# One message-passing layer over 50000 nodes and 25000 edges

A Trainium2 kernel in raw Bass, and a series of changes to it. Each change is traced through the code, then its result is given.

The first block runs 49 steps of 512 edges: the Pool queue gathers both end rows of each edge, VectorE and ScalarE normalise the gathered rows and 1024 nodes per step, and TensorE transposes them and computes the messages, kept in `msgs`. It also computes each node's first update product and x plus h plus the output bias, which DMAs store in `hu_d` and `xh_d`, and a table of the edge tiles that reach each group. The second block runs 98 groups of 512 nodes, summing messages in PSUM with one-hot matmuls over a high and a low part of every message, then applying the second update weights. Buffers are reused by slot or half, the loops are unrolled by 4 or 8, and counted semaphores order every engine and DMA.

## The inputs

The reference program's inputs, by name, type and shape:

~~~text
x: float32 [50000, 128]
src: int32 [25000]
dst: int32 [25000]
edge_attr_32: float32 [25000, 32]
L0_gnn_Wm1: float32 [288, 128]
L0_gnn_bm1: float32 [128]
L0_gnn_Wm2: float32 [128, 128]
L0_gnn_bm2: float32 [128]
L0_gnn_Wu1: float32 [256, 128]
L0_gnn_bu1: float32 [128]
L0_gnn_Wu2: float32 [128, 128]
L0_gnn_bu2: float32 [128]
~~~

## The kernel

This version passes the check below.

~~~python
from contextlib import ExitStack
import numpy as np
import concourse.bass as bass
from concourse import mybir
F32 = mybir.dt.float32
F32R = mybir.dt.float32r
I32 = mybir.dt.int32
ALU = mybir.AluOpType
ACT = mybir.ActivationFunctionType
AX_X = mybir.AxisListType.X
P = 128
N, E, D, DE = 50000, 25000, 128, 32
W = 4 * P
STEPS = -(-E // W)
ET = 4 * STEPS
SPARE = 3
GROUPS = -(-N // W)
LAST = N - W
NEW = (GROUPS - 1) * W
EPS = 1e-5
STAT = 12
TABLE = 18
assert GROUPS == 2 * STEPS and (NEW - LAST) % 4 == 0
def run_steps(eng, total, first, last, unroll, body):
    first, last = -(-first // unroll) * unroll, last // unroll * unroll
    for s in range(first):
        body(s, s % unroll, s // unroll)
    with eng.Fori(first // unroll, last // unroll) as use:
        for slot in range(unroll):
            body(use * unroll + slot, slot, use)
    for s in range(last, total):
        body(s, s % unroll, s // unroll)
def at_least(s, k):
    return not isinstance(s, int) or s >= k
def below(s, k):
    return not isinstance(s, int) or s < k
def build(nc, x, ends, dst_rows, dst_cols, edge_t, wm1, bm1, wm2, bm2, wu1, bu1, wu2, bu2, out):
    with ExitStack() as ctx:
        def sb(name, shape, dt=F32, on=ctx):
            return on.enter_context(nc.sbuf_tensor(name, shape, dt))
        def ps(name, shape, dt=F32):
            return ctx.enter_context(nc.psum_tensor(name, shape, dt))
        def sem(name):
            return ctx.enter_context(nc.semaphore(name))
        hu_d = nc.dram_tensor("hu_scratch", (GROUPS, P, W), F32).ap()
        xh_d = nc.dram_tensor("xh_scratch", (GROUPS, P, W), F32).ap()
        ext_d = nc.dram_tensor("extremes_scratch", (2, ET), F32).ap()
        rng_d = nc.dram_tensor("ranges_scratch", (GROUPS, 2), I32).ap()
        w_src, w_dst, w_msg = sb("w_src", [P, D]), sb("w_dst", [P, D]), sb("w_msg", [P, D])
        w_edge = sb("w_edge", [DE, D])
        w_uh, w_ua, w_out = sb("w_uh", [P, D]), sb("w_ua", [P, D]), sb("w_out", [P, D])
        b_m1, b_m2, b_u1 = sb("b_m1", [P, 1]), sb("b_m2", [P, 1]), sb("b_u1", [P, 1])
        b_out = sb("b_out", [P, W])
        dst_f = sb("dst_f", [P, ET + SPARE])
        node = sb("node", [P, W])
        minus_base = sb("minus_base", [P, GROUPS])
        ranges = sb("ranges", [1, GROUPS * 2], I32)
        msgs = sb("msgs", [P, ET + SPARE, D])
        hu_i, xh_i = sb("hu_i", [P, 4, W]), sb("xh_i", [P, 4, W])
        ht = sb("ht", [P, 2, 4, W])
        xh_o = sb("xh_o", [P, 2, 2, W])
        banks = [ps(f"bank{i}", [P, W]) for i in range(8)]
        s_w = sem("weights_loaded")
        s_idx = sem("indices_loaded")
        s_cst = sem("constants_made")
        s_pre = sem("table_steps")
        s_ext = sem("extremes_moved")
        s_rng = sem("ranges_moved")
        s_xn = [sem(f"nodes_loaded{i}") for i in range(4)]
        s_xg = [sem(f"ends_gathered{i}") for i in range(4)]
        s_cp = sem("ends_copied")
        s_stat = sem("stat")
        s_sd = sem("sd_ready")
        s_zv = sem("z_by_vector")
        s_za = sem("z_by_scalar")
        s_xs, s_xh = sem("x_and_h_summed"), sem("xh_ready")
        s_tr = sem("transposed")
        s_ht = sem("ht_ready")
        s_hus, s_hu = sem("wh_summed"), sem("wh_ready")
        s_m1, s_m2, s_msg = sem("m1_summed"), sem("m2_summed"), sem("msg_summed")
        s_m1t, s_m2t, s_msgs = sem("m1t_ready"), sem("m2t_ready"), sem("msgs_ready")
        s_sto = [sem(f"scratch_stored{i}") for i in range(2)]
        s_ldh = [sem(f"hu_loaded{i}") for i in range(4)]
        s_ldx = [sem(f"xh_loaded{i}") for i in range(4)]
        s_hot, s_hot_x = sem("onehots_ready"), sem("more_onehots_ready")
        s_hi, s_hi_x = sem("high_parts_ready"), sem("more_high_parts_ready")
        s_lo, s_lo_x = sem("low_parts_ready"), sem("more_low_parts_ready")
        s_used = [sem(f"further_tiles_used{i}") for i in range(2)]
        s_agg = sem("u_summed")
        s_pre_u = sem("pre_u_ready")
        s_ut = sem("u_ready")
        s_o = sem("out_summed")
        s_fin = sem("out_ready")
        s_out = [sem(f"out_stored{i}") for i in range(4)]
        def load_hu(sp, g, slot):
            sp.dma_start(hu_i[:, slot, :], hu_d[g]).then_inc(s_ldh[slot], 16)
        def load_xh(sp, g, slot):
            sp.dma_start(xh_i[:, slot, :], xh_d[g]).then_inc(s_ldx[slot], 16)
        with ExitStack() as one:
            ident = sb("ident", [P, P], on=one)
            ends_all = sb("ends_all", [P, STEPS, 8], I32, on=one)
            ends_now = sb("ends_now", [P, 8, 8], I32, on=one)
            dst_i = sb("dst_i", [P, ET + SPARE], I32, on=one)
            minus_i = sb("minus_i", [P, GROUPS], I32, on=one)
            rows_i = sb("rows_i", [ET // 2, 2, P], I32, on=one)
            ext = sb("ext", [ET // 2, 2, 2], on=one)
            base_i = sb("base_i", [GROUPS, 1], I32, on=one)
            first, last = sb("first", [GROUPS, 1], on=one), sb("last", [GROUPS, 1], on=one)
            lo_f, hi_f = sb("lo_f", [GROUPS, 1], on=one), sb("hi_f", [GROUPS, 1], on=one)
            rng_i = sb("rng_i", [GROUPS, 2], I32, on=one)
            xg = sb("xg", [P, 4, 8, D], on=one)
            xn = sb("xn", [P, 4, 8, D], on=one)
            zn = sb("zn", [P, 2, 8, D], on=one)
            edge = sb("edge", [DE, 4, W], on=one)
            bn = sb("bn", [P, 2, 16, 6], on=one)
            pair, diff = sb("pair", [P, 16, 2], on=one), sb("diff", [P, 16], on=one)
            sq, var, sd = (sb(n, [P, 16], on=one) for n in ("sq", "var", "sd"))
            veps, r0, r1, r2 = (sb(n, [P, 16], on=one) for n in ("veps", "r0", "r1", "r2"))
            mean, rstd, shift = (sb(n, [P, 2, 16], on=one) for n in ("mean", "rstd", "shift"))
            m1t, m2t = sb("m1t", [P, W], on=one), sb("m2t", [P, W], on=one)
            spare = zn[:, 0, :, :].rearrange("p t d -> p (t d)")
            ext_all = spare[:, 0:2 * ET].rearrange("p (a k) -> p a k", a=2)
            up_f, down_f = spare[:, 2 * ET:3 * ET], spare[:, 3 * ET:4 * ET]
            spare = zn[:, 1, :, :].rearrange("p t d -> p (t d)")[0:GROUPS]
            reaches, hit = spare[:, 0:ET], spare[:, ET:2 * ET]
            ahead, behind = spare[:, 2 * ET:3 * ET], spare[:, 3 * ET:4 * ET]
            rows_f = xh_o[0:ET // 2, 0, 0, 0:2 * P].rearrange("q (k e) -> q k e", k=2)
            node_i = xh_o[:, 0, 1, :].bitcast(I32)
            up_i, down_i = xh_o[:, 1, 0, 0:ET].bitcast(I32), xh_o[:, 1, 0, ET:2 * ET].bitcast(I32)
            p_tr, (p_m1, p_m2, p_msg, p_hu) = banks[0:4], banks[4:8]
            def sync_1(sp):
                sp.dma_start(ends_all[:], ends).then_inc(s_idx, 16)
                sp.dma_start(rows_i[:], dst_rows).then_inc(s_ext, 16)
                def load_nodes(s, slot):
                    if below(s, STEPS - 1):
                        sp.dma_start(xn[:, slot].rearrange("p (h j) d -> p h (j d)", h=2),
                                     x[bass.ds(s * 2 * W, 2 * W), :].rearrange("(h p j) d -> p h (j d)", h=2, p=P)
                                     ).then_inc(s_xn[slot], 16)
                    else:
                        for h, row in enumerate((s * 2 * W, LAST)):
                            sp.dma_start(xn[:, slot, 4 * h:4 * h + 4],
                                         x[row:row + W, :].rearrange("(p j) d -> p j d", p=P)).then_inc(s_xn[slot], 16)
                    sp.dma_start(edge[:, slot], edge_t[:, bass.ds(s * W, W)]).then_inc(s_xn[slot], 16)
                load_nodes(0, 0)
                sp.dma_start(dst_i[:], dst_cols).then_inc(s_ext, 16)
                sp.dma_start(b_m1[:], bm1).then_inc(s_w, 16)
                sp.dma_start(b_m2[:], bm2).then_inc(s_w, 16)
                sp.dma_start(b_u1[:], bu1).then_inc(s_w, 16)
                sp.wait_ge(s_pre, 3)
                for a in range(2):
                    sp.dma_start(ext_d[a].rearrange("(q k) -> q k", k=2), ext[:, a, :]).then_inc(s_ext, 16)
                load_nodes(1, 1)
                sp.wait_ge(s_ext, 64)
                for a in range(2):
                    sp.dma_start(ext_all[:, a, :], ext_d[a].partition_broadcast(P)).then_inc(s_ext, 16)
                for to, of in ((w_src, wm1[0:D]), (w_dst, wm1[D:2 * D]), (w_edge, wm1[2 * D:2 * D + DE]), (w_msg, wm2),
                               (w_ua, wu1[D:2 * D])):
                    sp.dma_start(to[:], of).then_inc(s_w, 16)
                load_nodes(2, 2)
                load_nodes(3, 3)
                for to, of in ((w_uh, wu1[0:D]), (w_out, wu2), (b_out, bu2)):
                    sp.dma_start(to[:], of).then_inc(s_w, 16)
                sp.wait_ge(s_pre, TABLE)
                sp.dma_start(rng_d, rng_i[:]).then_inc(s_rng, 16)
                sp.wait_ge(s_rng, 16)
                sp.dma_start(ranges[:], rng_d.rearrange("(o g) c -> o (g c)", o=1)).then_inc(s_rng, 16)
                def body(s, slot, use):
                    if not below(s, STEPS - 1) and below(s, STEPS + 1):
                        for g in range(2 * (s - STEPS + 1), 2 * (s - STEPS + 2)):
                            load_hu(sp, g, g)
                            load_xh(sp, g, g)
                    if below(s, STEPS - 1) and at_least(s, 3):
                        sp.wait_ge(s_xh, 2 * (s - 2))
                        sp.wait_ge(s_m1, s - 2)
                        load_nodes(s + 1, (slot + 1) % 4)
                    if at_least(s, 3):
                        to, half = bass.ds(2 * (s - 3), 2), (slot + 1) % 2
                        sp.wait_ge(s_ht, 4 * (s - 2))
                        sp.wait_ge(s_hu, 2 * (s - 2))
                        sp.dma_start(hu_d[to].rearrange("g p f -> p g f"), ht[:, half, 2:4]).then_inc(s_sto[half], 16)
                        sp.wait_ge(s_xh, 2 * (s - 2))
                        sp.dma_start(xh_d[to].rearrange("g p f -> p g f"), xh_o[:, half]).then_inc(s_sto[half], 16)
                run_steps(sp, STEPS + 3, 4, STEPS - 2, 4, body)
                sp.wait_ge(s_rng, 32)
            def gpsimd_1(pool):
                pool.iota(base_i[:], [[0, 1]], base=0, channel_multiplier=W).then_inc(s_cst, 1)
                pool.iota(up_i, [[1, ET]], base=1, channel_multiplier=0).then_inc(s_cst, 1)
                pool.iota(down_i, [[-1, ET]], base=ET, channel_multiplier=0).then_inc(s_cst, 1)
                pool.iota(node_i, [[1, 4], [4, P]], base=0, channel_multiplier=0).then_inc(s_cst, 1)
                pool.iota(minus_i[:], [[-W, GROUPS]], base=0, channel_multiplier=0).then_inc(s_cst, 1)
                pool.memset(ident[:], 0.0).then_inc(s_cst, 1)
                pool.memset(msgs[:, ET:, :], 0.0).then_inc(s_cst, 1)
                pool.wait_ge(s_idx, 16)
                pool.tensor_copy(ends_now[:, 0:4], ends_all[:, 0:4, :]).then_inc(s_cp, 1)
                pool.wait_ge(s_cp, 1)
                def body(s, slot8, use8):
                    slot = slot8 % 4
                    if slot % 2 == 1 and at_least(s, 3):
                        pool.wait_ge(s_tr, 4 * (s - 2) - 2)
                        pool.wait_ge(s_cp, 4 * use8 + (slot8 + 1) // 2)
                        if at_least(s, 5):
                            pool.wait_ge(s_xg[slot - 1], 128 * (2 * use8 + slot8 // 4))
                            pool.wait_ge(s_xg[slot], 128 * (2 * use8 + slot8 // 4))
                    if slot % 2 == 1 and below(s, STEPS - 3):
                        n = 2 if below(s, STEPS - 4) else 1
                        to = (slot8 + 3) % 8
                        pool.tensor_copy(ends_now[:, to:to + n], ends_all[:, bass.ds(s + 3, n), :]).then_inc(s_cp, 1)
                    for t in range(8):
                        pool.indirect_dma_start(
                            xg[:, slot, t, :], None, x,
                            bass.IndirectOffsetOnAxis(ap=ends_now[:, slot8, t:t + 1], axis=0)).then_inc(s_xg[slot], 16)
                    if not at_least(s, 1):
                        pool.wait_ge(s_cst, 6)
                        pool.affine_select(out=ident[:], in_=ident[:], compare_op=ALU.not_equal, fill=1.0, base=0,
                                           pattern=[[-1, P]], channel_multiplier=1).then_inc(s_cst, 1)
                run_steps(pool, STEPS, 8, STEPS - 4, 8, body)
            def start_table(dve, did):
                dve.wait_ge(s_ext, 32)
                did(dve.tensor_copy(rows_f, rows_i[:]))
                did(dve.tensor_reduce(ext[:, 0, :], rows_f, AX_X, ALU.min), False)
                did(dve.tensor_reduce(ext[:, 1, :], rows_f, AX_X, ALU.max), False)
                did(dve.tensor_copy(dst_f[:], dst_i[:]), False)
                dve.wait_ge(s_cst, 5)
                did(dve.tensor_copy(node[:], node_i), False)
                did(dve.tensor_copy(minus_base[:], minus_i[:]), False)
                did(dve.tensor_copy(up_f, up_i), False)
                did(dve.tensor_copy(down_f, down_i))
                did(dve.memset(minus_base[:, GROUPS - 1:GROUPS], -float(LAST)), False)
                did(dve.tensor_scalar(first[:], base_i[:], float(LAST), None, ALU.min), False)
                did(dve.tensor_scalar(last[:], base_i[:], float(LAST), float(W - 1), ALU.min, ALU.add))
            def finish_table(dve, did):
                dve.wait_ge(s_ext, 96)
                did(dve.tensor_scalar(reaches, ext_all[0:GROUPS, 1, :], first[:], None, ALU.is_ge))
                did(dve.scalar_tensor_tensor(out=hit, in0=ext_all[0:GROUPS, 0, :], scalar=last[:],
                                             in1=reaches, op0=ALU.is_le, op1=ALU.mult))
                dve.tensor_tensor(ahead, hit, up_f[0:GROUPS], ALU.mult)
                did(dve.tensor_tensor(behind, hit, down_f[0:GROUPS], ALU.mult))
                dve.tensor_reduce(hi_f[:], ahead, AX_X, ALU.max)
                did(dve.tensor_reduce(lo_f[:], behind, AX_X, ALU.max))
                did(dve.tensor_scalar(r0[0:GROUPS, 0:1], lo_f[:], 2.0, None, ALU.max))
                dve.tensor_scalar(rng_i[:, 0:1], r0[0:GROUPS, 0:1], -1.0, float(ET), ALU.mult, ALU.add)
                did(dve.tensor_scalar(r1[0:GROUPS, 0:1], r0[0:GROUPS, 0:1], -1.0, float(ET + 2), ALU.mult, ALU.add))
                did(dve.tensor_tensor(rng_i[:, 1:2], r1[0:GROUPS, 0:1], hi_f[:], ALU.max))
            VECTOR_TILES = 9
            assert 8 < VECTOR_TILES < 12
            def vector_1(dve):
                steps = [0]
                def did(ins, wait=True):
                    steps[0] += 1
                    ins.then_inc(s_pre, 1)
                    if wait:
                        dve.wait_ge(s_pre, steps[0])
                start_table(dve, did)
                def stat_of_nodes(s, slot, t):
                    dve.bn_stats(bn[:, slot % 2, 8 + t, :], xn[:, slot, t, :])
                def stat_of_ends(s, slot, use):
                    dve.wait_ge(s_xg[slot], 128 * use + 128)
                    for t in range(8):
                        ins = dve.bn_stats(bn[:, slot % 2, t, :], xg[:, slot, t, :])
                    ins.then_inc(s_stat, 1)
                def statistics(s, slot, between):
                    half = slot % 2
                    if at_least(s, 2):
                        dve.wait_ge(s_za, 2 * (s - 1))
                        dve.wait_ge(s_zv, 3 * (s - 1))
                    dve.wait_ge(s_stat, STAT * s + 1)
                    dve.tensor_tensor(pair[:], bn[:, half, :, 1:3], bn[:, half, :, 4:6], ALU.add).then_inc(s_stat, 1)
                    dve.tensor_tensor(diff[:], bn[:, half, :, 1], bn[:, half, :, 4], ALU.subtract).then_inc(s_stat, 1)
                    between(0)
                    dve.wait_ge(s_stat, STAT * s + 3)
                    dve.scalar_tensor_tensor(out=sq[:], in0=diff[:], scalar=0.25, in1=diff[:], op0=ALU.mult,
                                             op1=ALU.mult).then_inc(s_stat, 1)
                    dve.tensor_scalar(mean[:, half], pair[:, :, 0], 0.5, None, ALU.mult).then_inc(s_stat, 1)
                    between(1)
                    dve.wait_ge(s_stat, STAT * s + 5)
                    dve.scalar_tensor_tensor(out=var[:], in0=pair[:, :, 1], scalar=1.0 / D, in1=sq[:], op0=ALU.mult,
                                             op1=ALU.add).then_inc(s_stat, 1)
                    between(2)
                    dve.wait_ge(s_stat, STAT * s + 6)
                    dve.tensor_scalar(veps[:], var[:], EPS, None, ALU.add).then_inc(s_stat, 1)
                    for i in range(3, 6):
                        between(i)
                    dve.wait_ge(s_sd, s + 1)
                    dve.reciprocal(r0[:], sd[:]).then_inc(s_stat, 1)
                    between(6)
                    dve.wait_ge(s_stat, STAT * s + 8)
                    dve.scalar_tensor_tensor(out=r1[:], in0=r0[:], scalar=-0.5, in1=r0[:], op0=ALU.mult,
                                             op1=ALU.mult).then_inc(s_stat, 1)
                    between(7)
                    dve.wait_ge(s_stat, STAT * s + 9)
                    dve.tensor_tensor(r2[:], r1[:], veps[:], ALU.mult).then_inc(s_stat, 1)
                    between(8)
                    dve.wait_ge(s_stat, STAT * s + 10)
                    dve.scalar_tensor_tensor(out=rstd[:, half], in0=r2[:], scalar=1.5, in1=r0[:], op0=ALU.add,
                                             op1=ALU.mult).then_inc(s_stat, 1)
                    between(9)
                    dve.wait_ge(s_stat, STAT * s + 11)
                    dve.scalar_tensor_tensor(out=shift[:, half], in0=mean[:, half], scalar=-1.0, in1=rstd[:, half], op0=ALU.mult,
                                             op1=ALU.mult).then_inc(s_stat, 1)
                    between(10)
                    between(11)
                def x_plus_h(s, slot, h):
                    half = slot % 2
                    dve.scalar_tensor_tensor(
                        out=xh_o[:, half, h, :].rearrange("p (j d) -> p j d", j=4), in0=zn[:, half, 4 * h:4 * h + 4, :],
                        scalar=0.0, in1=xn[:, slot, 4 * h:4 * h + 4, :], op0=ALU.max, op1=ALU.add).then_inc(s_xs, 1)
                def add_b_out(s, slot, h):
                    dve.wait_ge(s_xs, 2 * s + h + 1)
                    dve.tensor_tensor(xh_o[:, slot % 2, h, :], xh_o[:, slot % 2, h, :], b_out[:], ALU.add
                                      ).then_inc(s_xh, 1)
                def normalise(s, slot):
                    if at_least(s, 2):
                        dve.wait_ge(s_tr, 4 * (s - 1))
                        dve.wait_ge(s_xs, 2 * (s - 1))
                    for t in range(VECTOR_TILES):
                        if t < 8:
                            of = to = xg[:, slot, t, :]
                        else:
                            of, to = xn[:, slot, t - 8, :], zn[:, slot % 2, t - 8, :]
                        ins = dve.tensor_scalar(to, of, mean[:, slot % 2, t:t + 1], rstd[:, slot % 2, t:t + 1],
                                                ALU.subtract, ALU.mult)
                        if t in (3, 7, VECTOR_TILES - 1):
                            ins.then_inc(s_zv, 1)
                def body(s, slot, use):
                    prev, prev2 = (slot - 1) % 4, (slot - 2) % 4
                    if below(s, STEPS):
                        dve.wait_ge(s_xn[slot], 32 * use + 32 + (0 if below(s, STEPS - 1) else 16))
                    def between(i):
                        if i < 8 and below(s, STEPS):
                            stat_of_nodes(s, slot, i)
                        if i == 8 and at_least(s, 2):
                            dve.wait_ge(s_za, 2 * (s - 1))
                            dve.wait_ge(s_zv, 3 * (s - 1))
                            if at_least(s, 4):
                                dve.wait_ge(s_sto[slot % 2], 64 * use + (32 if slot >= 2 else 0) - 32)
                        if i in (8, 9) and at_least(s, 2):
                            x_plus_h(s - 2, prev2, i - 8)
                        if i >= 10 and at_least(s, 2):
                            if not at_least(s, 3):
                                dve.wait_ge(s_w, 16 * 11)
                            add_b_out(s - 2, prev2, i - 10)
                    if at_least(s, 1) and below(s, STEPS + 1):
                        statistics(s - 1, prev, between)
                        normalise(s - 1, prev)
                    else:
                        for i in range(12):
                            between(i)
                    if not at_least(s, 1):
                        finish_table(dve, did)
                        assert steps[0] == TABLE
                    if below(s, STEPS):
                        stat_of_ends(s, slot, use)
                run_steps(dve, STEPS + 2, 4, STEPS - 1, 4, body)
            def scalar_1(act):
                act.wait_ge(s_w, 16 * 11)
                def body(s, slot, use):
                    has_norm = at_least(s, 1) and below(s, STEPS + 1)
                    has_msg = at_least(s, 2)
                    prev = (slot - 1) % 4
                    def normalise(tiles):
                        for t in tiles:
                            ins = act.activation(zn[:, prev % 2, t - 8, :], xn[:, prev, t - 8, :], ACT.Identity,
                                                 bias=shift[:, prev % 2, t:t + 1], scale=rstd[:, prev % 2, t:t + 1])
                        ins.then_inc(s_za, 1)
                    def relu(qs):
                        for q in qs:
                            act.wait_ge(s_tr, 4 * (s - 1) + q + 1)
                            act.activation(ht[:, prev % 2, q, :], p_tr[q][:], ACT.Relu).then_inc(s_ht, 1)
                    def w_h(s, half, n):
                        act.wait_ge(s_hus, 2 * s + n + 1)
                        act.activation(ht[:, half, 2 + n, :], p_hu[:], ACT.Identity, bias=b_u1[:]).then_inc(s_hu, 1)
                    if has_norm:
                        act.wait_ge(s_stat, STAT * (s - 1) + 7)
                        act.activation(sd[:], veps[:], ACT.Sqrt).then_inc(s_sd, 1)
                    if at_least(s, 3):
                        w_h(s - 3, (slot - 3) % 2, 1)
                    if has_msg:
                        act.wait_ge(s_m1, s - 1)
                        act.activation(m1t[:], p_m1[:], ACT.Relu, bias=b_m1[:]).then_inc(s_m1t, 1)
                        w_h(s - 2, slot % 2, 0)
                    if has_norm:
                        act.wait_ge(s_stat, STAT * (s - 1) + 12)
                        normalise(range(VECTOR_TILES, 12))
                    if has_msg:
                        act.wait_ge(s_m2, s - 1)
                        act.activation(m2t[:], p_m2[:], ACT.Relu, bias=b_m2[:]).then_inc(s_m2t, 1)
                    if has_norm:
                        normalise(range(12, 16))
                    if has_norm:
                        relu(range(2))
                    if has_msg:
                        act.wait_ge(s_msg, s - 1)
                        act.activation(msgs[:, bass.ds(4 * (s - 2), 4), :], p_msg[:].rearrange("p (j d) -> p j d", j=4),
                                       ACT.Copy).then_inc(s_msgs, 1)
                    if has_norm:
                        if at_least(s, 3):
                            act.wait_ge(s_sto[prev % 2], 64 * use + (-32, 0, 0, 32)[slot])
                        relu(range(2, 4))
                    if not below(s, STEPS + 1):
                        w_h(s - 2, slot % 2, 1)
                run_steps(act, STEPS + 2, 4, STEPS - 1, 4, body)
            def tensor_1(pe):
                pe.wait_ge(s_w, 16 * 11)
                pe.wait_ge(s_cst, 8)
                def transposes(s, slot, qs):
                    for q in qs:
                        pe.wait_ge(s_zv, 3 * s + min(q, 2) + 1)
                        if q >= 2:
                            pe.wait_ge(s_za, 2 * s + q - 1)
                        if at_least(s, 1):
                            pe.wait_ge(s_ht, 4 * (s - 1) + q + 1)
                        for j in range(4):
                            of = xg[:, slot, 4 * q + j, :] if q < 2 else zn[:, slot % 2, 4 * (q - 2) + j, :]
                            ins = pe.transpose(p_tr[q][:, j * P:(j + 1) * P], of, ident[:])
                        ins.then_inc(s_tr, 1)
                def w_h(s, slot, n):
                    pe.wait_ge(s_ht, 4 * s + 3 + n)
                    if n or at_least(s, 1):
                        pe.wait_ge(s_hu, 2 * s + n)
                    pe.matmul(p_hu[:], w_uh[:], ht[:, slot % 2, 2 + n, :], start=True, stop=True).then_inc(s_hus, 1)
                def messages(s, slot, use, part):
                    if part == 0:
                        pe.wait_ge(s_ht, 4 * s + 2)
                        pe.wait_ge(s_xn[slot], 32 * use + 32 + (0 if below(s, STEPS - 1) else 16))
                        if at_least(s, 1):
                            pe.wait_ge(s_m1t, s)
                        pe.matmul(p_m1[:], w_src[:], ht[:, slot % 2, 0, :], start=True, stop=False)
                        pe.matmul(p_m1[:], w_dst[:], ht[:, slot % 2, 1, :], start=False, stop=False)
                        pe.matmul(p_m1[:], w_edge[:], edge[:, slot, :], start=False, stop=True).then_inc(s_m1, 1)
                        w_h(s, slot, 0)
                    if part == 1:
                        pe.wait_ge(s_m1t, s + 1)
                        pe.matmul(p_m2[:], w_msg[:], m1t[:], start=True, stop=True).then_inc(s_m2, 1)
                        w_h(s, slot, 1)
                    if part == 2:
                        pe.wait_ge(s_m2t, s + 1)
                        if at_least(s, 1):
                            pe.wait_ge(s_msgs, s)
                        for j in range(4):
                            ins = pe.matmul(p_msg[:, j * D:(j + 1) * D], m2t[:, j * P:(j + 1) * P], w_ua[:],
                                            start=True, stop=True)
                        ins.then_inc(s_msg, 1)
                def body(s, slot, use):
                    prev, prev2 = (slot - 1) % 4, (slot - 2) % 4
                    for part, qs in enumerate(((), (0, 1), (2, 3))):
                        if at_least(s, 2):
                            messages(s - 2, prev2, use - (slot < 2), part)
                        if at_least(s, 1) and below(s, STEPS + 1):
                            transposes(s - 1, prev, qs)
                run_steps(pe, STEPS + 2, 4, STEPS - 1, 4, body)
            with nc.Block() as block:
                block.sync(sync_1)
                block.gpsimd(gpsimd_1)
                block.vector(vector_1)
                block.scalar(scalar_1)
                block.tensor(tensor_1)
        with ExitStack() as two:
            hot = sb("hot", [P, 16, W], F32R, on=two)
            high, low = sb("high", [P, 16, D], F32R, on=two), sb("low", [P, 16, D], F32R, on=two)
            u_t = sb("u_t", [P, 2, W], on=two)
            out_o = xh_o[:].rearrange("p a b w -> p (a b) w")
            p_agg, p_out = banks[0:4], banks[4:8]
            def sync_2(sp):
                for half in range(2):
                    sp.wait_ge(s_sto[half], 32 * ((STEPS + 1 - half) // 2))
                def store(g, slot):
                    sp.wait_ge(s_fin, g + 1)
                    if below(g, GROUPS - 1):
                        rows, of = out[bass.ds(g * W, W), :], out_o[:, slot, :]
                    else:
                        rows, of = out[NEW:N, :], out_o[(NEW - LAST) // 4:P, slot, :]
                    sp.dma_start(rows.rearrange("(p j) d -> p (j d)", j=4), of).then_inc(s_out[slot], 16)
                def body(g, slot, use):
                    if at_least(g, 3) and below(g, GROUPS - 1):
                        sp.wait_ge(s_ut, g - 2)
                        load_hu(sp, g + 1, (slot + 1) % 4)
                    if below(g, GROUPS) and at_least(g, 4):
                        sp.wait_ge(s_fin, g - 3)
                        load_xh(sp, g, slot)
                    if at_least(g, 4):
                        store(g - 4, slot)
                run_steps(sp, GROUPS + 4, 4, GROUPS, 4, body)
                for slot in range(4):
                    sp.wait_ge(s_out[slot], 16 * len(range(slot, GROUPS, 4)))
            class EdgeTiles:
                def __init__(self, eng, name):
                    self.eng = eng
                    self.regs = [eng.alloc_register(f"{name}_range{i}") for i in range(8)]
                    self.count = eng.alloc_register(f"{name}_count")
                    eng.reg_mov(self.count, 0)
                    self.in_pair = [eng.alloc_register(f"{name}_in_pair{i}") for i in range(2)]
                    for count in self.in_pair:
                        eng.reg_mov(count, 1)
                def up_to(self):
                    self.eng.reg_add(self.count, self.count, 1)
                    return self.eng.snap(self.count, min_val=1, max_val=GROUPS * ET)
                def wait_for_slot(self, pair):
                    count = self.in_pair[pair]
                    self.eng.wait_ge(s_used[pair], self.eng.snap(count, min_val=1, max_val=GROUPS * ET))
                    self.eng.reg_add(count, count, 1)
                def visit(self, g, slot, regular, more):
                    eng = self.eng
                    if slot == 0:
                        n = 8 if below(g, GROUPS - 3) else 2 * (GROUPS - g)
                        eng.load(self.regs[0:n], ranges[0:1, bass.ds(g * 2, n)])
                    lo = eng.snap(self.regs[2 * slot], min_val=0, max_val=ET - 2)
                    hi = eng.snap(self.regs[2 * slot + 1], min_val=2, max_val=ET)
                    regular(lo, 2 * slot, 0)
                    with eng.If(hi > lo + 2):
                        more(lo + 2, 8 + slot, None)
                        with eng.If(hi > lo + 3):
                            with eng.Fori(lo + 3, hi, 4) as k:
                                more(k, 12, 0)
                                more(k + 1, 13, 0)
                                with eng.If(hi > k + 2):
                                    more(k + 2, 14, 1)
                                    more(k + 3, 15, 1)
                    regular(lo + 1, 2 * slot + 1, 1)
            def gpsimd_2(pool):
                tiles = EdgeTiles(pool, "pool")
                def body(g, slot, use):
                    def part(k, at):
                        return pool.tensor_tensor(low[:, at, :], msgs[:, k, :], high[:, at, :].bitcast(F32), ALU.subtract)
                    def regular(k, at, n):
                        pool.wait_ge(s_hi, 2 * g + n + 1)
                        part(k, at).then_inc(s_lo, 1)
                    def more(k, at, pair):
                        pool.wait_ge(s_hi_x, tiles.up_to())
                        part(k, at).then_inc(s_lo_x, 1)
                    tiles.visit(g, slot, regular, more)
                run_steps(pool, GROUPS, 4, GROUPS, 4, body)
            def vector_2(dve):
                tiles = EdgeTiles(dve, "dve")
                def onehots(g, slot):
                    def onehot(k, at):
                        return dve.tensor_scalar(hot[:, at, :], node[:], dst_f[:, bass.ds(k, 1)],
                                                 minus_base[:, bass.ds(g, 1)], ALU.subtract, ALU.is_equal)
                    def regular(k, at, n):
                        onehot(k, at).then_inc(s_hot, 1)
                    def more(k, at, pair):
                        if pair is not None:
                            tiles.wait_for_slot(pair)
                        tiles.up_to()
                        onehot(k, at).then_inc(s_hot_x, 1)
                    if at_least(g, 4):
                        dve.wait_ge(s_agg, g - 3)
                    tiles.visit(g, slot, regular, more)
                def add_w_h(g, slot, use):
                    dve.wait_ge(s_agg, g + 1)
                    dve.wait_ge(s_ldh[slot], 16 * use + 16)
                    dve.tensor_tensor(hu_i[:, slot, :], p_agg[slot][:], hu_i[:, slot, :], ALU.add).then_inc(s_pre_u, 1)
                def finish(g, slot, use):
                    dve.wait_ge(s_o, g + 1)
                    dve.wait_ge(s_ldx[slot], 16 * use + 16)
                    if at_least(g, 4):
                        dve.wait_ge(s_out[slot], 16 * use)
                    elif not at_least(g, 1):
                        for half in range(2):
                            dve.wait_ge(s_sto[half], 32 * ((STEPS + 1 - half) // 2))
                    dve.tensor_tensor(out_o[:, slot, :], p_out[slot][:], xh_i[:, slot, :], ALU.add).then_inc(s_fin, 1)
                def body(g, slot, use):
                    if below(g, GROUPS):
                        onehots(g, slot)
                    if at_least(g, 2) and below(g, GROUPS + 2):
                        add_w_h(g - 2, (slot - 2) % 4, use - (slot < 2))
                    if at_least(g, 4):
                        finish(g - 4, slot, use - 1)
                run_steps(dve, GROUPS + 4, 8, GROUPS, 4, body)
            def scalar_2(act):
                tiles = EdgeTiles(act, "act")
                def high_parts(g, slot):
                    def part(k, at):
                        return act.activation(high[:, at, :], msgs[:, k, :], ACT.Copy)
                    def regular(k, at, n):
                        part(k, at).then_inc(s_hi, 1)
                    def more(k, at, pair):
                        if pair is not None:
                            tiles.wait_for_slot(pair)
                        tiles.up_to()
                        part(k, at).then_inc(s_hi_x, 1)
                    if at_least(g, 4):
                        act.wait_ge(s_agg, g - 3)
                    tiles.visit(g, slot, regular, more)
                def u_of(g, slot):
                    act.wait_ge(s_pre_u, g + 1)
                    if at_least(g, 2):
                        act.wait_ge(s_o, g - 1)
                    act.activation(u_t[:, slot % 2, :], hu_i[:, slot, :], ACT.Relu).then_inc(s_ut, 1)
                def body(g, slot, use):
                    if below(g, GROUPS):
                        high_parts(g, slot)
                    if at_least(g, 2):
                        u_of(g - 2, (slot - 2) % 4)
                run_steps(act, GROUPS + 2, 4, GROUPS, 4, body)
            def tensor_2(pe):
                tiles = EdgeTiles(pe, "pe")
                for pair in range(2):
                    pe.matmul(p_out[0][:, 0:D], w_out[:], w_out[:], start=True, stop=True).then_inc(s_used[pair], 2)
                def sums(g, slot):
                    to = p_agg[slot][:]
                    def add(at, stop, start=False):
                        pe.matmul(to, low[:, at, :], hot[:, at, :], start=start, stop=False, skip_group_check=True)
                        return pe.matmul(to, high[:, at, :], hot[:, at, :], start=False, stop=stop,
                                         skip_group_check=True)
                    def regular(k, at, n):
                        pe.wait_ge(s_hot, 2 * g + n + 1)
                        pe.wait_ge(s_lo, 2 * g + n + 1)
                        ins = add(at, n == 1, n == 0)
                        if n == 1:
                            ins.then_inc(s_agg, 1)
                    def more(k, at, pair):
                        count = tiles.up_to()
                        pe.wait_ge(s_hot_x, count)
                        pe.wait_ge(s_lo_x, count)
                        ins = add(at, False)
                        if pair is not None:
                            ins.then_inc(s_used[pair], 1)
                    if at_least(g, 4):
                        pe.wait_ge(s_pre_u, g - 3)
                    tiles.visit(g, slot, regular, more)
                def outs(g, slot):
                    to = p_out[slot]
                    if at_least(g, 4):
                        pe.wait_ge(s_fin, g - 3)
                    pe.wait_ge(s_ut, g + 1)
                    for j in range(4):
                        ins = pe.matmul(to[:, j * D:(j + 1) * D], u_t[:, slot % 2, j * P:(j + 1) * P],
                                        w_out[:], start=True, stop=True)
                    ins.then_inc(s_o, 1)
                def body(g, slot, use):
                    if at_least(g, 3):
                        outs(g - 3, (slot - 3) % 4)
                    if below(g, GROUPS):
                        sums(g, slot)
                run_steps(pe, GROUPS + 3, 8, GROUPS, 4, body)
            with nc.Block() as block:
                block.sync(sync_2)
                block.gpsimd(gpsimd_2)
                block.vector(vector_2)
                block.scalar(scalar_2)
                block.tensor(tensor_2)
def kernel(**inputs):
    import concourse.bacc as bacc
    from concourse.bass_utils import run_bass_kernel_spmd
    src, dst = np.asarray(inputs["src"]), np.asarray(inputs["dst"])
    pad = ET * P - E
    both = np.stack([np.pad(a, (0, pad)).reshape(STEPS, 4, P) for a in (src, dst)], 1)
    ends = both.reshape(STEPS, 8, P).transpose(2, 0, 1)
    dst_rows = np.pad(dst, (0, pad), mode="edge").reshape(ET // 2, 2, P)
    dst_cols = np.pad(dst, (0, pad + SPARE * P), constant_values=-1).reshape(ET + SPARE, P).T
    edge_t = np.pad(np.asarray(inputs["edge_attr_32"]), ((0, pad), (0, 0))).T
    def get(name):
        return np.asarray(inputs["L0_gnn_" + name])
    arrays = {
        "x": np.asarray(inputs["x"]), "ends": ends, "dst_rows": dst_rows, "dst_cols": dst_cols, "edge_t": edge_t,
        "wm1": get("Wm1"), "bm1": get("bm1").reshape(D, 1), "wm2": get("Wm2"), "bm2": get("bm2").reshape(D, 1),
        "wu1": get("Wu1"), "bu1": get("bu1").reshape(D, 1), "wu2": get("Wu2"),
        "bu2": np.broadcast_to(get("bu2"), (P, 4, D)).reshape(P, W),
    }
    arrays = {k + "_in": np.ascontiguousarray(v) for k, v in arrays.items()}
    nc = bacc.Bacc("TRN2", target_bir_lowering=False, num_devices=1)
    args = [nc.dram_tensor(k, v.shape, mybir.dt.from_np(v.dtype), kind="ExternalInput").ap() for k, v in arrays.items()]
    out = nc.dram_tensor("out", (N, D), F32, kind="ExternalOutput").ap()
    build(nc, *args, out)
    return run_bass_kernel_spmd(nc, [arrays], core_ids=[0]).results[0]["out"]
~~~

## The check

Each version is built for the chip and then run in the instruction-level simulator with its race detector on. The run must end, and the outputs must be finite and agree with the reference within bounds. A version can fail by a data race (a PSUM bank conflict among them), a semaphore race, a deadlock, NaN or inf, wrong values, a read of memory that it has not written, or a refusal by the build. The simulator fills memory that was never written with NaN and refuses most reads of bytes that still belong to an earlier tile.

## Change 1, to the kernel above

This one passes the check and is taken as given; a later change starts from it.

~~~diff
--- before.py
+++ after.py
@@ -82,7 +82,9 @@
         s_sto = [sem(f"scratch_stored{i}") for i in range(2)]
         s_ldh = [sem(f"hu_loaded{i}") for i in range(4)]
         s_ldx = [sem(f"xh_loaded{i}") for i in range(4)]
-        s_hot, s_hot_x = sem("onehots_ready"), sem("more_onehots_ready")
+        s_hot, s_hot_x = sem("first_onehots_ready"), sem("more_onehots_ready")
+        s_hot_a, s_hot_v = sem("last_onehots_by_scalar"), sem("last_onehots_by_vector")
+        s_rel, s_dist, s_one = sem("places_in_group_ready"), sem("distances_ready"), sem("ones_made")
         s_hi, s_hi_x = sem("high_parts_ready"), sem("more_high_parts_ready")
         s_lo, s_lo_x = sem("low_parts_ready"), sem("more_low_parts_ready")
         s_used = [sem(f"further_tiles_used{i}") for i in range(2)]
~~~

## Change 2, on top of change 1

~~~diff
--- before.py
+++ after.py
@@ -460,6 +460,8 @@
             hot = sb("hot", [P, 16, W], F32R, on=two)
             high, low = sb("high", [P, 16, D], F32R, on=two), sb("low", [P, 16, D], F32R, on=two)
             u_t = sb("u_t", [P, 2, W], on=two)
+            place, ones = sb("place", [P, 4], on=two), sb("ones", [P, 1], on=two)
+            dist = sb("dist", [P, W], on=two)
             out_o = xh_o[:].rearrange("p a b w -> p (a b) w")
             p_agg, p_out = banks[0:4], banks[4:8]
             def sync_2(sp):
@@ -500,13 +502,15 @@
                     count = self.in_pair[pair]
                     self.eng.wait_ge(s_used[pair], self.eng.snap(count, min_val=1, max_val=GROUPS * ET))
                     self.eng.reg_add(count, count, 1)
-                def visit(self, g, slot, regular, more):
+                def visit(self, g, slot, regular, more, before=None):
                     eng = self.eng
                     if slot == 0:
                         n = 8 if below(g, GROUPS - 3) else 2 * (GROUPS - g)
                         eng.load(self.regs[0:n], ranges[0:1, bass.ds(g * 2, n)])
                     lo = eng.snap(self.regs[2 * slot], min_val=0, max_val=ET - 2)
                     hi = eng.snap(self.regs[2 * slot + 1], min_val=2, max_val=ET)
+                    if before is not None:
+                        before(lo + 1)
                     regular(lo, 2 * slot, 0)
                     with eng.If(hi > lo + 2):
                         more(lo + 2, 8 + slot, None)
@@ -529,7 +533,15 @@
                     def more(k, at, pair):
                         pool.wait_ge(s_hi_x, tiles.up_to())
                         part(k, at).then_inc(s_lo_x, 1)
-                    tiles.visit(g, slot, regular, more)
+                    def place_of(k):
+                        if slot < 3:
+                            if at_least(g, 4):
+                                pool.wait_ge(s_dist, 3 * use + slot - 2)
+                            pool.tensor_tensor(place[:, slot:slot + 1], dst_f[:, bass.ds(k, 1)],
+                                               minus_base[:, bass.ds(g, 1)], ALU.add).then_inc(s_rel, 1)
+                    if not at_least(g, 1):
+                        pool.memset(ones[:], 1.0).then_inc(s_one, 1)
+                    tiles.visit(g, slot, regular, more, place_of)
                 run_steps(pool, GROUPS, 4, GROUPS, 4, body)
             def vector_2(dve):
                 tiles = EdgeTiles(dve, "dve")
@@ -538,7 +550,10 @@
                         return dve.tensor_scalar(hot[:, at, :], node[:], dst_f[:, bass.ds(k, 1)],
                                                  minus_base[:, bass.ds(g, 1)], ALU.subtract, ALU.is_equal)
                     def regular(k, at, n):
-                        onehot(k, at).then_inc(s_hot, 1)
+                        if n == 0:
+                            onehot(k, at).then_inc(s_hot, 1)
+                        elif slot == 3:
+                            onehot(k, at).then_inc(s_hot_v, 1)
                     def more(k, at, pair):
                         if pair is not None:
                             tiles.wait_for_slot(pair)
@@ -570,11 +585,24 @@
                 run_steps(dve, GROUPS + 4, 8, GROUPS, 4, body)
             def scalar_2(act):
                 tiles = EdgeTiles(act, "act")
-                def high_parts(g, slot):
+                def high_parts(g, slot, use):
                     def part(k, at):
                         return act.activation(high[:, at, :], msgs[:, k, :], ACT.Copy)
                     def regular(k, at, n):
+                        count = 3 * use + slot + 1
+                        if n == 1 and slot < 3:
+                            act.wait_ge(s_rel, count)
+                            if at_least(g, 1):
+                                act.wait_ge(s_hot_a, count - 1)
+                            act.activation(dist[:], node[:], ACT.Abs, bias=place[:, slot:slot + 1], scale=-1.0
+                                           ).then_inc(s_dist, 1)
                         part(k, at).then_inc(s_hi, 1)
+                        if n == 1 and slot < 3:
+                            act.wait_ge(s_dist, count)
+                            if not at_least(g, 1):
+                                act.wait_ge(s_one, 1)
+                            act.activation(hot[:, at, :], dist[:], ACT.Relu, bias=ones[:], scale=-1.0
+                                           ).then_inc(s_hot_a, 1)
                     def more(k, at, pair):
                         if pair is not None:
                             tiles.wait_for_slot(pair)
@@ -590,7 +618,7 @@
                     act.activation(u_t[:, slot % 2, :], hu_i[:, slot, :], ACT.Relu).then_inc(s_ut, 1)
                 def body(g, slot, use):
                     if below(g, GROUPS):
-                        high_parts(g, slot)
+                        high_parts(g, slot, use)
                     if at_least(g, 2):
                         u_of(g - 2, (slot - 2) % 4)
                 run_steps(act, GROUPS + 2, 4, GROUPS, 4, body)
@@ -598,14 +626,19 @@
                 tiles = EdgeTiles(pe, "pe")
                 for pair in range(2):
                     pe.matmul(p_out[0][:, 0:D], w_out[:], w_out[:], start=True, stop=True).then_inc(s_used[pair], 2)
-                def sums(g, slot):
+                def sums(g, slot, use):
                     to = p_agg[slot][:]
                     def add(at, stop, start=False):
                         pe.matmul(to, low[:, at, :], hot[:, at, :], start=start, stop=False, skip_group_check=True)
                         return pe.matmul(to, high[:, at, :], hot[:, at, :], start=False, stop=stop,
                                          skip_group_check=True)
                     def regular(k, at, n):
-                        pe.wait_ge(s_hot, 2 * g + n + 1)
+                        if n == 0:
+                            pe.wait_ge(s_hot, g + 1)
+                        elif slot < 3:
+                            pe.wait_ge(s_hot_a, 3 * use + slot + 1)
+                        else:
+                            pe.wait_ge(s_hot_v, use + 1)
                         pe.wait_ge(s_lo, 2 * g + n + 1)
                         ins = add(at, n == 1, n == 0)
                         if n == 1:
@@ -633,7 +666,7 @@
                     if at_least(g, 3):
                         outs(g - 3, (slot - 3) % 4)
                     if below(g, GROUPS):
-                        sums(g, slot)
+                        sums(g, slot, use)
                 run_steps(pe, GROUPS + 3, 8, GROUPS, 4, body)
             with nc.Block() as block:
                 block.sync(sync_2)
~~~

The change has scalar_2 build the last regular one-hot of slots 0 to 2, as Relu(1 - |place - node|), from a place that gpsimd_2 computes. Two things are to be checked: whether the counts on s_rel, s_dist and s_hot_a keep place and dist from being overwritten before their last read, and whether the formula gives is_equal's exact zeros and ones, padded edges included.

In group g = 4·use + slot with slot below 3, `place_of` raises `s_rel` to 3·use + slot + 1, the `count` ScalarE waits for before the Abs. Before rewriting a column Pool waits `s_dist` at `3 * use + slot - 2`, three lower: the Abs of group g − 4, that column's last reader. `dist` is one buffer; the Relu waits `s_dist` at `count`, and the next Abs waits `s_hot_a` at `count - 1`, the preceding Relu. `place_of` precedes Pool's `s_hi` waits in `visit`, so no circle forms. `tensor_2` waits g + 1 on `s_hot`, 3·use + slot + 1 on `s_hot_a` or use + 1 on `s_hot_v`, each its single writer's count. ScalarE rewrites `hot` only behind `act.wait_ge(s_agg, g - 3)`.

`place` is dst minus the group's base and `node` runs from 0 to 511, all integers far below 2^24, so fp32 holds them exactly. Equality gives distance 0 and Relu(1) = 1; any other pair gives a distance of 1 or more and Relu yields 0. A padded `dst_f` of -1 gives a place of -1 or less, hence zero everywhere.

Verdict: it passes the check.

Result: the version passed the check.

## Change 3, to the kernel above

~~~diff
--- before.py
+++ after.py
@@ -369,6 +369,13 @@
                     def w_h(s, half, n):
                         act.wait_ge(s_hus, 2 * s + n + 1)
                         act.activation(ht[:, half, 2 + n, :], p_hu[:], ACT.Identity, bias=b_u1[:]).then_inc(s_hu, 1)
+                    def store(s, half):
+                        to = bass.ds(2 * s, 2)
+                        act.wait_ge(s_ht, 4 * (s + 1))
+                        act.wait_ge(s_hu, 2 * (s + 1))
+                        act.dma_start(hu_d[to].rearrange("g p f -> p g f"), ht[:, half, 2:4]).then_inc(s_sto[half], 16)
+                        act.wait_ge(s_xh, 2 * (s + 1))
+                        act.dma_start(xh_d[to].rearrange("g p f -> p g f"), xh_o[:, half]).then_inc(s_sto[half], 16)
                     if has_norm:
                         act.wait_ge(s_stat, STAT * (s - 1) + 7)
                         act.activation(sd[:], veps[:], ACT.Sqrt).then_inc(s_sd, 1)
@@ -381,6 +388,8 @@
                     if has_norm:
                         act.wait_ge(s_stat, STAT * (s - 1) + 12)
                         normalise(range(VECTOR_TILES, 12))
+                    if at_least(s, 3):
+                        store(s - 3, (slot + 1) % 2)
                     if has_msg:
                         act.wait_ge(s_m2, s - 1)
                         act.activation(m2t[:], p_m2[:], ACT.Relu, bias=b_m2[:]).then_inc(s_m2t, 1)
~~~

The change gives scalar_1 a store function that issues DMAs from ht and xh_o to hu_d and xh_d and increments s_sto, leaving sync_1 as it was. Two things are to be checked: whether every wait on s_sto implies that all stores reading the half to be overwritten have finished, and whether all DMA writes to one block of hu_d or xh_d are ordered.

Each step but the last now puts four DMAs on one `s_sto[half]`, two from `sync_1` and two from `store`. A half gains 64 per step where the waits are written for 32. At s = 3 ScalarE's wait, `64 * use + (-32, 0, 0, 32)[slot]` = 32, can be met by SP's two stores while ScalarE's own DMA still reads `ht[:, 0, 2:4]`, which `relu(range(2, 4))` then overwrites. That is one fault, but this wait stands after the `store` call in the same body, and VectorE's first one is in step 4.

At s = 3 `sync_1` has `to` = blocks 0 and 1 and half 0, and `store(s - 3, (slot + 1) % 2)` is `store(0, 0)`. Both wait for `s_ht` at 4 and `s_hu` at 2, then write `hu_d[0:2]`, one on SP's queue and one on ScalarE's. Neither waits for the other's completion, and the Trainium skill's "DMA: Bandwidth & Descriptors" leaves only a completion semaphore as order. The two writes of `hu_d` race. Both are meant to write the same bytes, but the doubled count is a fault even so.

Verdict: it fails with a data race.

Result: the version failed with a data race.

~~~text
RaceCondition: Single-core race (core 0)
WRITE(hu_scratch) without proper synchronization with prior op WRITE(hu_scratch) that updates scratch_stored0 to 16, but this WRITE only waited on scratch_stored0 >= 0. Both are SDMA packets (numbered per (queue, engine) ring, over the whole run, in the order their producers registered them): prior is packets on HWDGE queue of SP (qSPDynamicHW) engines 0,1,2,3,4,5,6,7,8,9,10,11,12,13,14,15 (#30 on engine 0); current is packets on HWDGE queue of Activation (qActDynamicHW) engines 0,1,2,3,4,5,6,7,8,9,10,11,12,13,14,15 (#0 on engine 0): different DMA queues, and nothing but a waited semaphore ord [cut]
[cut]
~~~

## Change 4, to the kernel above

~~~diff
--- before.py
+++ after.py
@@ -73,7 +73,7 @@
         s_sd = sem("sd_ready")
         s_zv = sem("z_by_vector")
         s_za = sem("z_by_scalar")
-        s_xs, s_xh = sem("x_and_h_summed"), sem("xh_ready")
+        s_xh = sem("xh_ready")
         s_tr = sem("transposed")
         s_ht = sem("ht_ready")
         s_hus, s_hu = sem("wh_summed"), sem("wh_ready")
@@ -89,6 +89,7 @@
         s_agg = sem("u_summed")
         s_pre_u = sem("pre_u_ready")
         s_ut = sem("u_ready")
+        s_sel, s_bias, s_bias_lo = sem("row_sel_steps"), sem("bias_rows_made"), sem("bias_low_made")
         s_o = sem("out_summed")
         s_fin = sem("out_ready")
         s_out = [sem(f"out_stored{i}") for i in range(4)]
@@ -297,21 +298,16 @@
                     dve.wait_ge(s_stat, STAT * s + 11)
                     dve.scalar_tensor_tensor(out=shift[:, half], in0=mean[:, half], scalar=-1.0, in1=rstd[:, half], op0=ALU.mult,
                                              op1=ALU.mult).then_inc(s_stat, 1)
-                    between(10)
-                    between(11)
-                def x_plus_h(s, slot, h):
-                    half = slot % 2
-                    dve.scalar_tensor_tensor(
-                        out=xh_o[:, half, h, :].rearrange("p (j d) -> p j d", j=4), in0=zn[:, half, 4 * h:4 * h + 4, :],
-                        scalar=0.0, in1=xn[:, slot, 4 * h:4 * h + 4, :], op0=ALU.max, op1=ALU.add).then_inc(s_xs, 1)
-                def add_b_out(s, slot, h):
-                    dve.wait_ge(s_xs, 2 * s + h + 1)
-                    dve.tensor_tensor(xh_o[:, slot % 2, h, :], xh_o[:, slot % 2, h, :], b_out[:], ALU.add
-                                      ).then_inc(s_xh, 1)
+                def x_plus_h(s, slot, t):
+                    to = xh_o[:, slot % 2, t // 4, (t % 4) * D:(t % 4 + 1) * D]
+                    ins = dve.scalar_tensor_tensor(out=to, in0=zn[:, slot % 2, t, :], scalar=0.0, in1=xn[:, slot, t, :],
+                                                   op0=ALU.max, op1=ALU.add)
+                    if t % 4 == 3:
+                        ins.then_inc(s_xh, 1)
                 def normalise(s, slot):
                     if at_least(s, 2):
                         dve.wait_ge(s_tr, 4 * (s - 1))
-                        dve.wait_ge(s_xs, 2 * (s - 1))
+                        dve.wait_ge(s_xh, 2 * (s - 1))
                     for t in range(VECTOR_TILES):
                         if t < 8:
                             of = to = xg[:, slot, t, :]
@@ -328,22 +324,18 @@
                     def between(i):
                         if i < 8 and below(s, STEPS):
                             stat_of_nodes(s, slot, i)
-                        if i == 8 and at_least(s, 2):
+                        if i == 0 and at_least(s, 2):
                             dve.wait_ge(s_za, 2 * (s - 1))
                             dve.wait_ge(s_zv, 3 * (s - 1))
                             if at_least(s, 4):
                                 dve.wait_ge(s_sto[slot % 2], 64 * use + (32 if slot >= 2 else 0) - 32)
-                        if i in (8, 9) and at_least(s, 2):
-                            x_plus_h(s - 2, prev2, i - 8)
-                        if i >= 10 and at_least(s, 2):
-                            if not at_least(s, 3):
-                                dve.wait_ge(s_w, 16 * 11)
-                            add_b_out(s - 2, prev2, i - 10)
+                        if i < 8 and at_least(s, 2):
+                            x_plus_h(s - 2, prev2, i)
                     if at_least(s, 1) and below(s, STEPS + 1):
                         statistics(s - 1, prev, between)
                         normalise(s - 1, prev)
                     else:
-                        for i in range(12):
+                        for i in range(10):
                             between(i)
                     if not at_least(s, 1):
                         finish_table(dve, did)
@@ -458,6 +450,8 @@
             hot = sb("hot", [P, 16, W], F32R, on=two)
             high, low = sb("high", [P, 16, D], F32R, on=two), sb("low", [P, 16, D], F32R, on=two)
             u_t = sb("u_t", [P, 2, W], on=two)
+            bias_rows, row_sel = sb("bias_rows", [P, W], F32R, on=two), sb("row_sel", [P, P], F32R, on=two)
+            row_sel_f = sb("row_sel_f", [P, P], on=two)
             out_o = xh_o[:].rearrange("p a b w -> p (a b) w")
             p_agg, p_out = banks[0:4], banks[4:8]
             def sync_2(sp):
@@ -518,6 +512,17 @@
                     regular(lo + 1, 2 * slot + 1, 1)
             def gpsimd_2(pool):
                 tiles = EdgeTiles(pool, "pool")
+                def bias_low():
+                    pool.memset(row_sel_f[:], 0.0).then_inc(s_sel, 1)
+                    pool.wait_ge(s_sel, 1)
+                    pool.memset(row_sel_f[0:1], 1.0).then_inc(s_sel, 1)
+                    pool.wait_ge(s_sel, 2)
+                    pool.memset(row_sel_f[P // 2:P // 2 + 1], 1.0).then_inc(s_sel, 1)
+                    pool.wait_ge(s_sel, 3)
+                    pool.wait_ge(s_bias, 1)
+                    pool.tensor_tensor(bias_rows[P // 2:P], b_out[P // 2:P], bias_rows[P // 2:P].bitcast(F32), ALU.subtract
+                                       ).then_inc(s_bias_lo, 1)
+                    pool.wait_ge(s_bias_lo, 1)
                 def body(g, slot, use):
                     def part(k, at):
                         return pool.tensor_tensor(low[:, at, :], msgs[:, k, :], high[:, at, :].bitcast(F32), ALU.subtract)
@@ -528,6 +533,8 @@
                         pool.wait_ge(s_hi_x, tiles.up_to())
                         part(k, at).then_inc(s_lo_x, 1)
                     tiles.visit(g, slot, regular, more)
+                    if not at_least(g, 1):
+                        bias_low()
                 run_steps(pool, GROUPS, 4, GROUPS, 4, body)
             def vector_2(dve):
                 tiles = EdgeTiles(dve, "dve")
@@ -589,6 +596,10 @@
                 def body(g, slot, use):
                     if below(g, GROUPS):
                         high_parts(g, slot)
+                    if not at_least(g, 1):
+                        act.activation(bias_rows[:], b_out[:], ACT.Copy).then_inc(s_bias, 1)
+                        act.wait_ge(s_sel, 3)
+                        act.activation(row_sel[:], row_sel_f[:], ACT.Copy).then_inc(s_bias, 1)
                     if at_least(g, 2):
                         u_of(g - 2, (slot - 2) % 4)
                 run_steps(act, GROUPS + 2, 4, GROUPS, 4, body)
~~~

The change makes x_plus_h work tile by tile and increment s_xh, removes add_b_out and s_xs, and builds bias_rows from b_out, and row_sel from constants, in the second block. Two things are to be checked: whether b_out still enters every row of out exactly once, and whether the s_xh counts cover all eight tile writes before xh_o is stored and xn or zn is reused.

`x_plus_h` now writes max(zn, 0) + xn into `xh_o`, and that sum is what reaches `xh_d` and later `xh_i`. In the second block ScalarE copies `b_out` to `bias_rows`, Pool replaces rows 64 to 127 by the remainder, and `row_sel` gets ones in rows 0 and 64; their product would be `b_out`, up to rounding, in all 128 rows. But `outs` fills `p_out` with four matmuls of `u_t` and `w_out`, each `start=True, stop=True`, and `finish` adds only `xh_i`. The bias enters zero times: each output element in column d lacks `bu2[d]`.

`s_xh` rises at t = 3 and t = 7, two per step, each on the last of four tiles in VectorE's queue, strict FIFO by the Trainium skill's "PSUM — Partial Sum Buffer". SP waits `2 * (s - 2)` before storing step s − 3 and before reloading its `xn` slot, and `normalise` waits `2 * (s - 1)` before rewriting the `zn` half of step s − 2. The ordering holds, so `out` is finite and complete, but it misses the output bias in every row.

Verdict: it gives wrong values.

Result: the version gave wrong values.

~~~text
output 0 (50000, 128): relative error 6.016e-02 (under 2e-2 is asked for); farthest at (6, 115): -0.8109651803970337 for -0.44857168197631836
~~~
